# A change to a kernel

A Trainium2 kernel in raw Bass. Each change is traced through the code before it is run; then its result is given, and at the end why.

## The inputs

From the reference program:

~~~python
kernel_name = 'mk_xattn_ffn_d4_seqx_r4_5b1764'
~~~

The reference program's inputs, by name, type and shape:

~~~text
x: float32 [2, 1024, 256]
ctx_1024: float32 [2, 77, 256]
fside_Bx16xSxS2_0: float32 [2, 16, 1024, 77]
mask_SxS_bc0: bool [1024, 1024]
mask_BxS2_bf1: bool [2, 77]
mask_Bx1xSxS2_bk1: bool [2, 1, 1024, 77]
mask_Bx1xSxS2_ik1: int32 [2, 1, 1024, 77]
L0_xattn_Wq: float32 [256, 256]
L0_xattn_Wk: float32 [256, 256]
L0_xattn_Wv: float32 [256, 256]
L0_xattn_hist_W: float32 [256, 512]
L0_xattn_hist_b: float32 [512]
L0_xattn_hist_ln_g: float32 [512]
L0_xattn_hist_ln_b: float32 [512]
L0_xattn_ctx_W1: float32 [512, 128]
L0_xattn_ctx_b1: float32 [128]
L0_xattn_ctx_W2: float32 [128, 1]
L0_xattn_ctx_b2: float32 [1]
L0_xattn_kg_W1: float32 [512, 256]
L0_xattn_kg_b1: float32 [256]
L0_xattn_kg_ln_g: float32 [256]
L0_xattn_kg_ln_b: float32 [256]
L0_xattn_kg_W2: float32 [256, 144]
L0_xattn_kg_b2: float32 [144]
L0_xattn_proj_W: float32 [256, 256]
L0_xattn_proj_b: float32 [256]
L0_ffn_w_gate: float32 [768, 256]
L0_ffn_w_up: float32 [768, 256]
L0_ffn_w_down: float32 [256, 768]
L1_xattn_ln_x_g: float32 [256]
L1_xattn_ln_x_b: float32 [256]
L1_xattn_ln_l_g: float32 [256]
L1_xattn_ln_l_b: float32 [256]
L1_xattn_qn_g: float32 [64]
L1_xattn_kn_g: float32 [64]
L1_xattn_Wq: float32 [256, 1024]
L1_xattn_Wkv: float32 [256, 2048]
L1_xattn_Wout: float32 [1024, 256]
L1_xattn_bout: float32 [256]
L1_ffn_gate_w: float32 [256, 8]
L1_ffn_w1: float32 [8, 256, 1024]
L1_ffn_w2: float32 [8, 1024, 256]
L2_xattn_Wq: float32 [256, 256]
L2_xattn_bq: float32 [256]
L2_xattn_Wk: float32 [256, 256]
L2_xattn_bk: float32 [256]
L2_xattn_Wv: float32 [256, 256]
L2_xattn_bv: float32 [256]
L2_xattn_Wo: float32 [256, 256]
L2_xattn_bo: float32 [256]
L2_ffn_Wr: float32 [256, 8]
L2_ffn_br: float32 [8]
L2_ffn_W1: float32 [8, 256, 1024]
L2_ffn_b1: float32 [8, 1024]
L2_ffn_W2: float32 [8, 1024, 256]
L2_ffn_b2: float32 [8, 256]
L3_xattn_Wq: float32 [256, 256]
L3_xattn_bq: float32 [256]
L3_xattn_Wk: float32 [256, 256]
L3_xattn_bk: float32 [256]
L3_xattn_Wv: float32 [256, 256]
L3_xattn_bv: float32 [256]
L3_xattn_Wo: float32 [256, 256]
L3_xattn_bo: float32 [256]
L3_ffn_gate_w: float32 [256, 8]
L3_ffn_w1: float32 [8, 256, 1024]
L3_ffn_b1: float32 [8, 1024]
L3_ffn_w2: float32 [8, 1024, 256]
L3_ffn_b2: float32 [8, 256]
~~~

## The kernel

This version passes the check below. Parts that the changes do not touch are left out, as marked.

~~~python
from contextlib import ExitStack
import concourse.bass as bass
from concourse import mybir
ALU = mybir.AluOpType
ACT = mybir.ActivationFunctionType
F32 = mybir.dt.float32
BF16 = mybir.dt.bfloat16
U8 = mybir.dt.uint8
I32 = mybir.dt.int32
U32 = mybir.dt.uint32
AX_X = mybir.AxisListType.X
RMAX = bass.bass_isa.ReduceOp.max
P = 128
B, S, D = 2, 1024, 256
NCTX = 77
H = 16
HD = D // H
T = B * S
TILES = T // P
TPB = S // P
# ... lines 21 to 24 left out
def chain(eng, sem, base=0):
    done = [0]
    def step(ins):
        done[0] += 1
        ins.then_inc(sem, 1)
        eng.wait_ge(sem, base + done[0])
        return ins
    step.done = done
    return step
# ... lines 34 to 37 left out
    def sb(self, name, shape, dt=F32):
        return self.ctx.enter_context(self.nc.sbuf_tensor(f"{self.tag}_{name}", shape, dt))
    def ps(self, name, shape, dt=F32):
        return self.ctx.enter_context(self.nc.psum_tensor(f"{self.tag}_{name}", shape, dt))
    def sem(self, name):
        made = self.ctx.enter_context(self.nc.semaphore(f"{self.tag}_{name}"))
        self.sems.append(made)
        return made
# ... lines 46 to 61 left out
        st = Stage(nc, ctx, "set")
# ... lines 63 to 95 left out
def layernorm_stage(nc, env, tag, src, dst_tok=None, dst_T=None, ahead=None, ahead_pool=None):
    with ExitStack() as ctx:
        st = Stage(nc, ctx, tag)
        stats = st.sb("stats", [P, TILES, 6])
        mean, var, rstd = (st.sb(n, [P, TILES]) for n in ("mean", "var", "rstd"))
        RING = 4
# ... lines 102 to 106 left out
        both = dst_tok is not None and dst_T is not None
# ... lines 108 to 168 left out
        st = Stage(nc, ctx, tag)
# ... lines 170 to 212 left out
        st = Stage(nc, ctx, "fin")
# ... lines 214 to 221 left out
        sb = lambda name, shape, dt=F32: ctx.enter_context(nc.sbuf_tensor(name, shape, dt))
        self.x = sb("x_res", [P, TILES, D])
        self.ctx_tok = sb("ctx_tok", [P, B, D])
        self.ident = sb("ident", [P, P])
# ... lines 226 to 239 left out
        st = Stage(nc, ctx, tag)
        sb, ps, sem = st.sb, st.ps, st.sem
# ... lines 242 to 252 left out
        aw, one = sb("aw", [1, B, NCTX]), sb("one", [1, B])
# ... lines 254 to 406 left out
F16 = mybir.dt.float16
# ... lines 408 to 457 left out
def project_qkv(nc, env, st, ctx, w, kern_dram, q_dram, k_dram, near_dram, mixed_dram, v, spill, size, mask, other):
# ... lines 459 to 462 left out
    half = H // DC
# ... lines 464 to 466 left out
    near, diag, before = st.sb("near", [P, S]), st.sb("diag", [P, S]), st.sb("before", [P, S + 1])
# ... lines 468 to 472 left out
        st.sem(n) for n in ("loaded", "zeroed", "y_done", "y_evac", "v_done", "v_evac", "stored", "coef_loaded", "ones_set",
                            "ind_lower", "ind_made"))
    begun, mixed, mix_parts, crossed, spills, spill_done, spill_evac = (
        st.sem(n) for n in ("begun", "mixed", "mix_parts", "crossed", "spills", "spill_done", "spill_evac"))
    topped, reduced, scaled, sized, q_halved, q_split, q_stored, halved, split, before_zero = (
        st.sem(n) for n in ("topped", "reduced", "scaled", "sized", "q_halved", "q_split", "q_stored", "halved", "split",
                            "before_zero"))
    mix_stored = [st.sem(f"mix_stored{u}") for u in range(2)]
    given, after, worst = st.sb("given", [P, TPB, S], U8), st.sb("after", [P, TPB, S]), st.sb("worst", [P, 1])
    mask_loaded, after_ones, after_made, differs, found, told_sum, told = (
        st.sem(n) for n in ("mask_loaded", "after_ones", "after_made", "differs", "found", "told_sum", "told"))
# ... lines 484 to 490 left out
        for dst, src in ((wq, "Wq"), (wk, "Wk"), (wv, "Wv")):
# ... lines 492 to 591 left out
    def _(dve):
# ... lines 593 to 618 left out
        step = chain(dve, crossed)
# ... lines 620 to 631 left out
        for i, (b, c, a) in enumerate(mixes):
            row, keys = mix[:, i % 2, :], qk[:, 1, b, c]
# ... lines 634 to 656 left out
def causal_mask(nc, env, st, banks, near_dram, mixed_dram, v, spill, size, oT, sums):
    sb, sem = lambda n, *a: st.sb("tri_" + n, *a), lambda n: st.sem("tri_" + n)
    FEATS = TAP * HD
    TOP = (64, 96)
    ROWS2 = TOP[1] + 1
    BUFS = 4
    GROUP = 4
    PER_ROUND = 2 * GROUP
    ROUNDS = HEADS // PER_ROUND
    SUMS = GROUP * HD
    WIN = P + 1
    EDGES = 4
# ... lines 669 to 671 left out
    before = [sum(len(c) for c in chunks[:j]) for j in range(TPB + 1)]
    CHUNKS = before[-1]
    q11, q2 = sb("q11", [2 * FEATS, BUFS, S], F16), sb("q2", [ROWS2, BUFS, S], F16)
    k12, k1 = sb("k12", [2 * FEATS, BUFS, S], F16), sb("k1", [ROWS2, BUFS, S], F16)
    vg = sb("vg", [P, 2, GROUP, TPB, P])
    own, prev = sb("own", [P, WIN]), sb("prev", [P, WIN])
    later, ident_b, ident_h = sb("later", [P, P], BF16), sb("ident_b", [P, P], BF16), sb("ident_h", [P, P], F16)
    off = sb("off", [P, PER_ROUND, 3, TPB])
    edge, part = sb("edge", [P, EDGES, WIN], F16), sb("part", [P, 2, WIN])
    pT = sb("pT", [P, 2, 2, 512])
    ntop = sb("ntop", [P, TPB])
    top_rows = sb("top_rows", [P, TPB, ROWS2], F16)
# ... lines 684 to 688 left out
    filled, off_ready, edge_part, edge_made, scored, top_ready, split_part, split_ready = (
        sem(n) for n in ("filled", "off_ready", "edge_part", "edge_made", "scored", "top_ready", "split_part", "split_ready"))
    top_turned, top_placed, t_done, t_part, t_edged, exped, weighed, o_evac, tables = (
        sem(n) for n in ("top_turned", "top_placed", "t_done", "t_part", "t_edged", "exped", "weighed", "o_evac", "tables"))
    FILLS = 13
# ... lines 694 to 722 left out
        step = chain(pool, filled)
# ... lines 724 to 726 left out
        for row in TOP:
# ... lines 728 to 732 left out
        step(nc.gpsimd.affine_select(out=later[:], in_=later[:], compare_op=ALU.is_ge, fill=NEG, base=0, pattern=[[-1, P]],
                                     channel_multiplier=1))
# ... lines 735 to 757 left out
    def on_tensor(pe):
        def score(h, r, t):
            u, n, s = r % BUFS, order[t], TPB * h + t
            if t == 0:
                i = h // PER_ROUND if isinstance(h, int) else h_round[0]
                pe.wait_ge(staged[u], (96 * (PER_ROUND // BUFS)) * i + 96 * (r // BUFS + 1))
            if not (isinstance(s, int) and s < 2):
                pe.wait_ge(top_ready, s - 1)
            if t == 1:
                pe.wait_ge(top_placed, h)
            queries = slice(n * P, (n + 1) * P)
            first = max(n * P - 1, 0)
            for a in range(0, (n + 1) * P, 512):
                z = min(a + 512, (n + 1) * P)
                nc.tensor.matmul(s_ps(t)[:, a:z], q11[:, u, queries], k12[:, u, a:z], start=True, stop=z <= first)
            nc.tensor.matmul(s_ps(t)[:, n * P:(n + 1) * P], ident_b[:], later[:], start=False, stop=False)
            pe.wait_ge(edge_made, s + 1)
            for a in range(0, (n + 1) * P, 512):
                lo, hi = max(a, first), min(a + 512, (n + 1) * P)
                if lo < hi:
                    last = nc.tensor.matmul(s_ps(t)[:, lo:hi], ident_h[:], edge[:, t % EDGES, lo - (n * P - 1):hi - (n * P - 1)],
                                            start=False, stop=True)
            last.then_inc(scored, 1)
        def turn_top(h):
            pe.wait_ge(split_ready, h + 1)
            for n in range(TPB):
                last = nc.tensor.matmul(m_ps[0:ROWS2, n * P:(n + 1) * P], top_rows[:, n, :], ident_h[:], start=True, stop=True)
            last.then_inc(top_turned, 1)
        def by_keys(h, r, j):
            u = r % BUFS
            if j == 0:
                pe.wait_ge(top_placed, h + 1)
# ... lines 790 to 797 left out
            last.then_inc(t_done, 1)
# ... lines 799 to 811 left out
        pe.sem_inc(scored, EDGES)
        pe.wait_ge(filled, FILLS)
# ... lines 814 to 816 left out
        def body(i, last):
            for r in range(PER_ROUND):
                h = PER_ROUND * i + r
                more = not (last and r == PER_ROUND - 1)
                def ahead(t):
# ... lines 822 to 838 left out
    def on_vector(dve):
# ... lines 840 to 844 left out
        dve.wait_ge(filled, FILLS)
        def top(h, t):
            n, s = order[t], TPB * h + t
            dve.wait_ge(scored, s + 1 + EDGES)
            if t == 0:
                dve.wait_ge(split_ready, h)
            nc.vector.tensor_reduce(ntop[:, n:n + 1], s_ps(t)[:, 0:(n + 1) * P], AX_X, ALU.max, negate=True).then_inc(top_ready, 1)
        def split(h):
            hi, lo = (top_rows[:, :, row] for row in TOP)
            dve.wait_ge(top_ready, TPB * h + TPB)
            dve.wait_ge(top_turned, h)
            nc.vector.tensor_copy(hi, ntop[:]).then_inc(split_part, 1)
            dve.wait_ge(split_part, h + 1)
            nc.vector.tensor_tensor(lo, ntop[:], hi, ALU.subtract).then_inc(split_ready, 1)
        def take_off(h, r, j):
# ... lines 860 to 862 left out
            flat = t_ps.rearrange("p a n -> p (a n)")
# ... lines 864 to 866 left out
            dve.wait_ge(t_done, s + 1)
# ... lines 868 to 876 left out
        def body(i, last):
# ... lines 878 to 882 left out
            for r in range(PER_ROUND):
                h = PER_ROUND * i + r
                more = not (last and r == PER_ROUND - 1)
# ... lines 886 to 898 left out
    def on_scalar(act):
        nc.scalar.activation(ntop_dummy[:], env.eps[:], ACT.Exp).then_inc(tables, 1)
        act.wait_ge(tables, 1)
        act.wait_ge(filled, FILLS)
        act.sem_inc(exped, 1)
        def place_top(h, r):
            act.wait_ge(top_turned, h + 1)
            nc.scalar.copy(q2[TOP[0]:ROWS2, r % BUFS, :], m_ps[TOP[0]:ROWS2, :]).then_inc(top_placed, 1)
# ... lines 907 to 920 left out
        def keep(i, r, h):
            act.wait_ge(weighed, CHUNKS * h + (CHUNKS + 2))
            rows = slice(r // GROUP * SUMS, (r // GROUP + 1) * SUMS)
            for c in range(2):
                cols = slice(c * 512, (c + 1) * 512)
                for dst, src in ((oT, o_ps[0:SUMS, c, :]), (sums, o_ps[SUMS:P, c, :])):
                    nc.scalar.copy(dst[rows, bass.ds(i, 1), cols].rearrange("p z t -> p (z t)"), src).then_inc(o_evac, 1)
# ... lines 928 to 932 left out
def any_mask(nc, env, st, tag, banks, kern_dram, mask, q_dram, k_dram, v, oT, sums):
    o_dram = nc.dram_tensor(f"{tag}_o", [HEADS, HD, ROWS * WINDOWS], F32).ap()
    sb, sem = lambda n, *a: st.sb("any_" + n, *a), lambda n: st.sem("any_" + n)
    seen, gone = sb("seen", [P, WINDOWS, S], U8), sb("gone", [P, WINDOWS, S], U8)
# ... lines 937 to 949 left out
        sem(n) for n in ("mask_zero", "mask_loaded", "kern_loaded", "mask_ready", "down_made", "staged", "stored",
                         "gathered"))
    band_ready, scored, masked, summed, top_ready, exped, turned, t_evac, o_done, o_ready, padded, tables, taken, banded, band_parts, hidden, inv_ready, normed = (
        sem(n) for n in ("band_ready", "scored", "masked", "summed", "top_ready", "exped", "turned", "t_evac", "o_done",
                         "o_ready", "padded", "tables", "taken", "banded", "band_parts", "hidden", "inv_ready", "normed"))
    def on_sync(sp):
# ... lines 956 to 962 left out
        for dst, at, i, first, last in loads:
            sp.dma_start(dst[at:at + last - first, i, :], m[first:last, :]).then_inc(mask_loaded, 16)
        sp.dma_start(kern[:], kern_dram.rearrange("b (h k) -> (b h) k", h=H).partition_broadcast(P)).then_inc(kern_loaded, 16)
# ... lines 966 to 969 left out
        with sp.Fori(0, HEADS) as g:
            sp.wait_ge(scored, WINDOWS * g)
# ... lines 972 to 977 left out
        sp.dma_start(oT[:], o_dram.rearrange("(i h) d t -> (h d) i t", h=H // DC)[:, :, 0:S]).then_inc(gathered, 16)
# ... lines 979 to 989 left out
    def on_tensor(pe):
        with pe.Fori(0, HEADS) as g:
            pe.wait_ge(staged, 32 * g + 32)
            for i in range(WINDOWS):
# ... lines 994 to 998 left out
                last.then_inc(scored, 1)
# ... lines 1000 to 1015 left out
    def on_vector(dve):
# ... lines 1017 to 1021 left out
        with dve.Fori(0, HEADS) as g:
# ... lines 1023 to 1042 left out
            for i in range(WINDOWS):
                s = WINDOWS * g + i
                dve.wait_ge(scored, s + 1)
# ... lines 1046 to 1051 left out
                nc.vector.tensor_reduce(ntop[:], z[:], AX_X, ALU.max, negate=True).then_inc(top_ready, 1)
# ... lines 1053 to 1059 left out
    def on_scalar(act):
        nc.scalar.activation(total[:], env.eps[:], ACT.Exp).then_inc(tables, 1)
        act.wait_ge(tables, 1)
        with act.Fori(0, HEADS) as g:
            for i in range(WINDOWS):
                s = WINDOWS * g + i
                act.wait_ge(top_ready, s + 1)
# ... lines 1067 to 1111 left out
I = 768
IC = I // P
# ... lines 1114 to 1119 left out
CHUNKS = T // 512
# ... lines 1121 to 1123 left out
        st = Stage(nc, ctx, tag)
# ... lines 1125 to 1139 left out
def quant_weights(nc, env, st, ctx, raw, raw_loaded, wT, wdT):
# ... lines 1141 to 1145 left out
    part = lambda k: raw[:, k * IC * D:(k + 1) * IC * D]
# ... lines 1147 to 1158 left out
    flat = [wT[:, 0].rearrange("p c i -> p (c i)"), wT[:, 1].rearrange("p c i -> p (c i)"), wdT[:].rearrange("p c d -> p (c d)")]
    @block.vector
    def _(dve):
        step = chain(dve, linked)
# ... lines 1163 to 1180 left out
    def _(act):
        for n in range(len(pieces) // 4):
# ... lines 1183 to 1185 left out
            nc.scalar.copy(flat[k][:, at0:at0 + 512], t_ps[:, n % 2, :]).then_inc(evacuated, 1)
def quant_unit(nc, env, st, ctx, xnT, wT, wdT, load_next):
    sb, ps, sem = st.sb, st.ps, st.sem
# ... lines 1189 to 1193 left out
    both = sb("both", [P, 2])
    rnd = sb("rnd", [P, 1])
    h_ps = [ps("h_ps0", [P, T]), ps("h_ps1", [P, T])]
    rnd_set, linked, top_ready, reduced, scale_ready, x_ready = (
        sem(n) for n in ("rnd_set", "linked", "top_ready", "reduced", "scale_ready", "x_ready"))
    h_done, up_evac, gate_evac, topped, g_lifted, g_whole, sig_ready, sig_lifted, sig_whole, gs_ready = (
        sem(n) for n in ("h_done", "up_evac", "gate_evac", "topped", "g_lifted", "g_whole", "sig_ready", "sig_lifted", "sig_whole",
                         "gs_ready"))
    u_lifted, u_whole, gs_lifted, gs_whole, o_ready, o_lifted, o_whole, y_done, added = (
        sem(n) for n in ("u_lifted", "u_whole", "gs_lifted", "gs_whole", "o_ready", "o_lifted", "o_whole", "y_done", "added"))
# ... lines 1204 to 1212 left out
    def _(pool):
        nc.gpsimd.memset(rnd[:], ROUND).then_inc(rnd_set, 1)
        for k in range(5):
            pool.wait_ge(top_ready, k + 1)
            nc.gpsimd.partition_all_reduce(col(amax, k), col(top, k), P, RMAX).then_inc(reduced, 1)
# ... lines 1218 to 1239 left out
    def largest(buf, k, o, done):
        nc.vector.tensor_reduce(tops[:, k - 1, o:o + 1], buf[:, o, :], AX_X, ALU.max, apply_absolute_value=True).then_inc(done, 1)
# ... lines 1242 to 1258 left out
    def _(dve):
        step = chain(dve, linked)
        def send(k, done, count):
            dve.wait_ge(done, count)
            nc.vector.tensor_reduce(col(top, k), tops[:, k - 1, :], AX_X, ALU.max).then_inc(top_ready, 1)
        def scales(k):
            dve.wait_ge(reduced, k + 1)
# ... lines 1266 to 1268 left out
        nc.vector.tensor_reduce(col(top, X), xnT[:].rearrange("p c t -> p (c t)"), AX_X, ALU.max,
                                apply_absolute_value=True).then_inc(top_ready, 1)
        scales(X)
        for n in range(CHUNKS):
            part = xnT[:, :, n * 512:(n + 1) * 512]
            step(nc.vector.tensor_scalar(part, part, col(inv, X), ROUND, ALU.mult, ALU.add))
            step(nc.vector.tensor_scalar(part, part, -ROUND, -QA - 1.0, ALU.add, ALU.max))
            nc.vector.tensor_scalar(part, part, QA, col(scale, X), ALU.min, ALU.mult).then_inc(x_ready, 1)
# ... lines 1277 to 1311 left out
        for n in range(CHUNKS):
            part = gate[:, :, n * 512:(n + 1) * 512]
            dve.wait_ge(o_lifted, n + 1)
            nc.vector.tensor_scalar(part, part, -ROUND, QA, ALU.add, ALU.min).then_inc(o_whole, 1)
# ... lines 1316 to 1324 left out
    def _(act):
        act.wait_ge(rnd_set, 1)
        def lift(buf, k, done):
            nc.scalar.activation(buf, buf, ACT.Identity, bias=rnd[:, 0:1], scale=col(inv, k)).then_inc(done, 1)
# ... lines 1329 to 1349 left out
DH = 64
INNER = H * DH
PAIRS = INNER // P
KT = TPB + 1
KEYS = S + NCTX
KPAD = KT * P
# ... lines 1356 to 1358 left out
class LatentWeights:
    def __init__(self, nc, ctx, args, name):
        st = Stage(nc, ctx, "lw")
        self.wq, self.wkv = st.sb("wq", [P, DC, INNER]), st.sb("wkv", [P, DC, 2 * INNER])
        self.loaded = st.sem("loaded")
        self.sources = ((self.wkv, args[f"{name}_Wkv"]), (self.wq, args[f"{name}_Wq"]))
# ... lines 1365 to 1370 stand in the diff
        st = Stage(nc, ctx, tag)
        sb = st.sb
        p = {n: sb(n, s) for n, s in (("mean", [P, TILES + B]), ("rstd", [P, TILES + B]), ("affine", [P, 4, DC]), ("gain", [P, 1]),
                                       ("gmax", [P, 1]), ("hide_key", [P, B]), ("v_scale", [P, 1]), ("y_scale", [P, 1]))}
        p["wq"], p["wkv"] = weights.wq, weights.wkv
# ... lines 1376 to 1381 stand in the diff
                sti = Stage(nc, inner, f"{tag}b{b}")
                qT, kT = sti.sb("qT", [P, 2, PAIRS, S], F16), sti.sb("kT", [P, 2, PAIRS, KEYS], F16)
                v = sti.sb("v", [P, KT, H, 2 * DH], F16)
                with ExitStack() as deep:
                    latent_project(nc, env, Stage(nc, deep, f"{tag}p{b}"), deep, b, p, qT, kT, v)
                with ExitStack() as deep:
                    latent_attend(nc, env, Stage(nc, deep, f"{tag}a{b}"), deep, b, p, qT, kT, v)
                with ExitStack() as deep:
                    latent_emit(nc, env, Stage(nc, deep, f"{tag}o{b}"), deep, w, b, p, qT)
def latent_norms(nc, env, outer, tag, args, w, p, weights):
    with ExitStack() as ctx:
        st = Stage(nc, ctx, tag + "n")
        stats = st.sb("stats", [P, TILES + B, 6])
        var = st.sb("var", [P, TILES + B])
        mask_in = st.sb("mask_in", [P, B, NCTX], U8)
        wout = st.sb("wout", [P, PAIRS, D])
# ... lines 1398 to 1405 stand in the diff
        block = ctx.enter_context(nc.Block())
        @block.sync
        def _(sp):
            sp.dma_start(wout[:], w("Wout").rearrange("(c p) n -> p c n", p=P)).then_inc(out_loaded, 16)
            for k, n in enumerate(("ln_l_g", "ln_x_g", "ln_l_b", "ln_x_b")):
                sp.dma_start(p["affine"][:, k, :], w(n).rearrange("(c p) -> p c", p=P), allow_slow_non_contiguous=True).then_inc(loaded, 16)
            for i, n in enumerate(("qn_g", "kn_g")):
                sp.dma_start(gains[:, i, :], w(n).partition_broadcast(P)).then_inc(loaded, 16)
            for half in range(2):
                rows = slice(half * DH, (half + 1) * DH)
# ... lines 1416 to 1419 left out
            sp.dma_start(hidden_key[0:NCTX], args["mask_BxS2_bf1"].rearrange("b k -> k b"), allow_slow_non_contiguous=True).then_inc(loaded, 16)
            sp.wait_ge(loaded, 192)
            sp.wait_ge(out_loaded, 16)
            sp.wait_ge(weights, 32)
# ... lines 1424 to 1432 stand in the diff
            step(nc.vector.memset(stats[:, TILES:, :], 0.0))
            with dve.Fori(0, TILES // UNROLL) as i:
                for u in range(UNROLL):
                    t = UNROLL * i + u
# ... lines 1437 to 1440 left out
            for k in range(2):
                nc.vector.tensor_reduce(top[:, k:k + 1], p["affine"][:, 2 * k:2 * k + 2, :].rearrange("p a c -> p (a c)"), AX_X, ALU.max,
                                        apply_absolute_value=True).then_inc(topped, 1)
# ... lines 1444 to 1448 left out
            nc.vector.tensor_reduce(top[:, 3:4], wout[:].rearrange("p c n -> p (c n)"), AX_X, ALU.max,
                                    apply_absolute_value=True).then_inc(topped, 1)
            dve.wait_ge(counted, TILES + B + DC)
            nc.vector.tensor_tensor(top[:, 2:3], scale[:, 0:1], scale[:, 1:2], ALU.max).then_inc(topped, 1)
            merge_stats(nc, step, p["mean"][:], var[:], stats, D)
            latents, context = slice(0, TILES), slice(TILES, TILES + B)
# ... lines 1455 to 1469 left out
            dve.wait_ge(reduced, 1)
# ... lines 1471 to 1474 left out
            nc.vector.tensor_scalar(out_scale, out_scale, HALF_TOP, None, ALU.mult).then_inc(down_ready, 1)
# ... lines 1476 to 1481 left out
            dve.wait_ge(wo_halved, 1)
            nc.vector.scalar_tensor_tensor(p["wo"][:, 1], wout[:], out_scale, p["wo"][:, 0], ALU.mult, ALU.subtract).then_inc(wo_split, 1)
            dve.wait_ge(wo_split, 1)
        @block.scalar
        def _(act):
            act.wait_ge(var_ready, 2)
            nc.scalar.activation(p["rstd"][:], var[:], ACT.Sqrt).then_inc(std_ready, 1)
            act.wait_ge(down_ready, 1)
            nc.scalar.activation(p["wo"][:, 0], wout[:], ACT.Identity, scale=scale[:, 1:2]).then_inc(wo_halved, 1)
def latent_project(nc, env, st, ctx, b, p, qT, kT, v):
    sb, ps, sem = st.sb, st.ps, st.sem
# ... lines 1493 to 1501 left out
        sem(n) for n in ("normed", "x_turned", "x_evac", "q_done", "k_done", "v_done", "v_halved", "v_split"))
    squared, summed, rooted, floored, inv_ready, scaled, turned, evacuated, table_loaded, halved = (
        sem(n) for n in ("squared", "summed", "rooted", "floored", "inv_ready", "scaled", "turned", "evacuated", "table_loaded", "halved"))
    block = ctx.enter_context(nc.Block())
    g0 = b * TPB
    LAST = TPB
# ... lines 1508 to 1522 left out
    def _(dve):
        def normalise(n, u, reuse):
# ... lines 1525 to 1527 left out
            if rows == P:
                src, col = tile_of(env.x, n + g0), bass.ds(n + g0, 1)
            else:
                src, col = env.ctx_tok[0:rows, b, :], slice(TILES + b, TILES + b + 1)
# ... lines 1532 to 1540 left out
        def scale(n):
# ... lines 1542 to 1548 left out
            for k in sides:
                if not (isinstance(n, int) and n == 0):
                    dve.wait_ge(turned, 4 * n + (2 * k - 2))
                src = (q_ps, k_ps)[k]
                nc.vector.tensor_tensor(qk[0:rows, k, :].rearrange("p (h d) -> p h d", h=H),
                                        src[0:rows, :].rearrange("p (h d) -> p h d", h=H),
                                        rn[0:rows, k, :].unsqueeze(2).to_broadcast([rows, H, DH]), ALU.mult).then_inc(scaled, 1)
        def rest(n, k):
            rows = rows_of(n)
            for half in range(2):
                dve.wait_ge(halved, 2 * side_at(n, k) + (half + 1))
                src = t_ps[:, half * 512:(half + 1) * 512].rearrange("p (c t) -> p c t", c=4)[:, :, 0:rows]
                hi, lo = ((qT, kT)[k][:, i, half * 4:(half + 1) * 4, bass.ds(n * P, rows)] for i in range(2))
                if k == 0:
                    nc.vector.tensor_tensor(lo, src, hi, ALU.subtract).then_inc(evacuated, 1)
                else:
                    nc.vector.scalar_tensor_tensor(lo, src, p["gain"][:, 0:1], hi, ALU.mult, ALU.subtract).then_inc(evacuated, 1)
# ... lines 1566 to 1569 left out
        def work(n, u):
            more = not (isinstance(n, int) and n == LAST)
# ... lines 1572 to 1592 left out
    def _(act):
# ... lines 1594 to 1611 left out
        def root(n):
# ... lines 1613 to 1616 left out
            src, dst = (ss[0:rows], rn[0:rows]) if len(sides_of(n)) == 2 else (ss[0:rows, 1, :], rn[0:rows, 1, :])
            nc.scalar.activation(dst, src, ACT.Sqrt, scale=1.0 / DH).then_inc(rooted, 1)
# ... lines 1619 to 1621 left out
        def halve(n, k):
            rows = rows_of(n)
            for half in range(2):
                act.wait_ge(turned, 2 * side_at(n, k) + (half + 1))
                dst = (qT, kT)[k][:, 0, half * 4:(half + 1) * 4, bass.ds(n * P, rows)]
                nc.scalar.activation(dst, t_ps[:, half * 512:(half + 1) * 512].rearrange("p (c t) -> p c t", c=4)[:, :, 0:rows],
                                     ACT.Identity, scale=1.0 if k == 0 else p["gain"][:, 0:1]).then_inc(halved, 1)
        def work(n, u):
            more = not (isinstance(n, int) and n == LAST)
# ... lines 1631 to 1651 left out
    def _(pe):
# ... lines 1653 to 1680 left out
        def turn_side(n, k):
            rows = rows_of(n)
            pe.wait_ge(scaled, side_at(n, k) + 1)
            for half in range(2):
                if not (isinstance(n, int) and n == 0 and k == 0):
                    pe.wait_ge(evacuated, 2 * side_at(n, k) + (half - 1))
                for c in range(4 * half, 4 * half + 4):
                    last = nc.tensor.transpose(t_ps[:, c * P:c * P + rows], qk[0:rows, k, c * P:(c + 1) * P],
                                               env.ident[0:rows, 0:rows])
                last.then_inc(turned, 1)
        def work(n, u):
            more = not (isinstance(n, int) and n == LAST)
            for k in range(2):
                if more and k in sides_of(n + 1):
# ... lines 1695 to 1697 left out
                if more and k == 0:
# ... lines 1699 to 1701 left out
            if more:
# ... lines 1703 to 1705 left out
            queries_or_keys(0, 0, k, False)
        turn_x(1, 1, True)
        values(0, 0, 0, False)
        values(0, 0, 1, True)
# ... lines 1710 to 1729 stand in the diff
    by_tile = o_ps[:, :, 0:PER_BANK * VW].rearrange("p b (n d) -> p b n d", d=VW)
    scores = lambda h, n: s_ps[:, 0:KEYS] if not (isinstance(h, int) and h == 0 and n % 2) else (
        banks[:, 0:3, :].rearrange("p a n -> p (a n)")[:, 0:KEYS])
    ntop_of = lambda h: mix[:, 0:QT] if isinstance(h, int) and h == 0 else s_ps[:, 3 * 512 - QT:]
    through = lambda h, n: QT * h + n if not (isinstance(h, int) and h == 0) else max(n - 1, 0)
# ... lines 1735 to 1742 stand in the diff
    block = ctx.enter_context(nc.Block())
    def pairs(eng, body):
        body(0, True, False)
        with eng.Fori(1, HEAD_PAIRS - 1) as i:
            body(i, False, False)
        body(HEAD_PAIRS - 1, False, True)
    def out_heads(i, u, part):
        return qT[:, part, bass.ds(i, 1), :].rearrange("p a (n d) -> p (a n) d", n=QT)[:, :, u * DH:(u + 1) * DH]
# ... lines 1751 to 1754 left out
            eng.wait_ge(rounded_dve, ON_DVE * h + (j - sum(a < j for a in BY_ACT) + 1))
    @block.sync
    def _(sp):
        def stage(i, u, reuse):
# ... lines 1759 to 1769 stand in the diff
            for part in range(2):
                cols = slice(part * DH, (part + 1) * DH)
                sp.dma_start(vh[:, u, 0:TPB, part, 0:DH], v[:, 0:TPB, head, cols].rearrange("p t a d -> p t (a d)")).then_inc(v_staged[u], 16)
                sp.dma_start(vh[0:NCTX, u, TPB, part, 0:DH], v[0:NCTX, TPB, head, cols].rearrange("p a d -> p (a d)")).then_inc(v_staged[u], 16)
        for u in range(2):
            stage(0, u, False)
        with sp.Fori(1, HEAD_PAIRS) as i:
            for u in range(2):
# ... lines 1778 to 1790 stand in the diff
            wait_rounded(pool, h, j)
            pool.wait_ge(lo_used, g + 1)
            nc.gpsimd.tensor_tensor(p_lo[0:rows, slot, :], p32[0:rows, slot, :], p_hi[0:rows, slot, :], ALU.subtract).then_inc(rested, 1)
        def body(i, first, last):
            for u in range(2):
                for j in range(KT):
                    rest(2 * i + u, u, j)
        pairs(pool, body)
    @block.tensor
# ... lines 1800 to 1806 stand in the diff
            for g in range(3):
                cols = slice(g * 512, min((g + 1) * 512, KEYS))
                nc.tensor.matmul(scores(h, n)[:, cols], q11[:, u, rows], k12[:, u, cols], start=True, stop=g < 2)
            nc.tensor.matmul(scores(h, n)[:, S:KEYS], ident_b[:], p["hide"][:, b, :], start=False, stop=True).then_inc(scored, 1)
        def turn_top(h):
            pe.wait_ge(split_ready, h + 1)
            for n in range(QT):
                last = nc.tensor.matmul(s_ps[0:ROWS2, n * P:(n + 1) * P], top_rows[:, n, :], ident[:], start=True, stop=True)
            last.then_inc(top_turned, 1)
        def by_keys(h, u, j, begun):
            rows = rows_of(j)
            keys = slice(j * P, j * P + rows)
            if j == 0:
                pe.wait_ge(top_placed, h + 1)
            for c in range(2):
                if begun:
                    pe.wait_ge(exped, EXPS * h + (2 * j + c - 1))
                cols = slice(c * 512, (c + 1) * 512)
                nc.tensor.matmul(t_ps[0:rows, c, :], k12[:, u, keys], q11[:, u, cols], start=True, stop=False)
                nc.tensor.matmul(t_ps[0:rows, c, :], k1[:, u, keys], q2[:, u, cols], start=False, stop=True).then_inc(t_done, 1)
        def weigh(weights, h, u, j, parts, used):
            rows, slot = rows_of(j), slot_of(u, j)
            for n in range(QT):
                bank, at = n // PER_BANK, n % PER_BANK * VW
                for part in parts:
                    wide = VW if part == 0 else DH
                    last = nc.tensor.matmul(o_ps[:, bank, at:at + wide], weights[0:rows, slot, n * P:(n + 1) * P],
                                            vh[0:rows, u, j, part, 0:wide],
                                            start=len(parts) > 1 and part == 0 and j == 0 and n % PER_BANK == 0,
                                            stop=len(parts) == 1 and j == KT - 1 and n % PER_BANK == PER_BANK - 1)
# ... lines 1837 to 1841 left out
            wait_rounded(pe, h, j)
            weigh(p_hi, h, u, j, (0, 1), hi_used)
        def weigh_lo(h, u, j):
            pe.wait_ge(rested, KT * h + (j + 1 + RING))
# ... lines 1846 to 1865 stand in the diff
                        by_keys(h + 1, 1 - u, 0, True)
# ... lines 1867 to 1872 stand in the diff
                    for n in ahead[1:]:
# ... lines 1874 to 1886 stand in the diff
                dve.wait_ge(split_ready, h)
            nc.vector.tensor_reduce(ntop_of(h)[:, n:n + 1], scores(h, n), AX_X, ALU.max, negate=True).then_inc(top_ready, 1)
        def split(h):
            hi, lo = (top_rows[:, :, r] for r in TOP)
            dve.wait_ge(top_ready, QT * h + QT)
            dve.wait_ge(top_turned, h)
            nc.vector.tensor_copy(hi, ntop_of(h)).then_inc(split_part, 1)
            dve.wait_ge(split_part, h + 1)
            nc.vector.tensor_tensor(lo, ntop_of(h), hi, ALU.subtract).then_inc(split_ready, 1)
        def round_off(h, u, j):
            g, slot, rows = KT * h + j, slot_of(u, j), rows_of(j)
# ... lines 1898 to 1901 left out
        def level(h):
            dve.wait_ge(lo_used, KT * h + (KT + RING))
            dve.wait_ge(o_split, h)
            nc.vector.reciprocal(inv[:], by_tile[:, :, :, DH]).then_inc(inverted, 1)
            dve.wait_ge(inverted, h + 1)
            nc.vector.tensor_tensor(mix.rearrange("p (b n d) -> p b n d", b=2, d=DH), by_tile[:, :, :, 0:DH],
                                    inv[:].unsqueeze(3).to_broadcast([P, 2, PER_BANK, DH]), ALU.mult).then_inc(levelled, 1)
        def out_rest(h, i, u):
            dve.wait_ge(o_halved, h + 1)
            nc.vector.tensor_tensor(out_heads(i, u, 1), mix.rearrange("p (n d) -> p n d", d=DH), out_heads(i, u, 0),
                                    ALU.subtract).then_inc(o_split, 1)
# ... lines 1913 to 1919 stand in the diff
                more = not (last and u == 1)
# ... lines 1921 to 1933 stand in the diff
        level(H - 1)
        out_rest(H - 1, HEAD_PAIRS - 1, 1)
        dve.wait_ge(o_split, H)
    @block.scalar
# ... lines 1938 to 1944 stand in the diff
        def round_off(h, u, j):
            g, slot, rows = KT * h + j, slot_of(u, j), rows_of(j)
            act.wait_ge(exped, 2 * g + 2)
            act.wait_ge(hi_used, g + 1)
            nc.scalar.copy(p_hi[0:rows, slot, :], p32[0:rows, slot, :]).then_inc(rounded_act, 1)
        def out_halve(h, i, u):
            act.wait_ge(levelled, h + 1)
            nc.scalar.copy(out_heads(i, u, 0), mix.rearrange("p (n d) -> p n d", d=DH)).then_inc(o_halved, 1)
        place_top(0, 0)
        def body(i, first, last):
            for u in range(2):
                h = 2 * i + u
                for j in range(KT):
                    rows, slot, g = rows_of(j), slot_of(u, j), KT * h + j
                    act.wait_ge(rested, g + 1)
                    for c in range(2):
                        act.wait_ge(t_done, EXPS * h + (2 * j + c + 1))
# ... lines 1962 to 1973 stand in the diff
    oT = st.sb("oT", [P, 2, 2, PAIRS, P], F16)
    bout = st.sb("bout", [P, D])
    t_ps, y_ps = st.ps("t_ps", [P, 2, 2, PAIRS * P], F16), st.ps("y_ps", [P, 4, 512])
    loaded, turned, hi_evac, lo_evac, y_done, biased, added = (
        st.sem(n) for n in ("loaded", "turned", "hi_evac", "lo_evac", "y_done", "biased", "added"))
# ... lines 1979 to 1990 left out
    def _(pe):
        def turn(n):
# ... lines 1993 to 1995 left out
            for part in range(2):
                for i in range(PAIRS):
                    last = nc.tensor.transpose(t_ps[:, n % 2, part, i * P:(i + 1) * P], o16[:, part, i, n * P:(n + 1) * P], p["ident"][:])
# ... lines 1999 to 2043 left out
        st = Stage(nc, ctx, tag)
# ... lines 2045 to 2091 left out
        st.sem(n) for n in ("lg_done", "shifted", "exped", "hot_ready", "counted", "linked", "slot_ready"))
# ... lines 2093 to 2130 left out
        step = chain(dve, linked)
# ... lines 2132 to 2185 left out
        st.sem(n) for n in ("x_turned", "x_evac", "h_done", "h_evac", "h_turned", "hT_evac", "y_done", "y_evac"))
# ... lines 2187 to 2326 left out
def cross_attention_stage(nc, env, tag, args, name, mask, side, hides):
    w = lambda n: args[f"{name}_{n}"]
    with ExitStack() as ctx:
        st = Stage(nc, ctx, tag)
        qT, kbd = st.sb("qT", [P, DC, T]), st.sb("kbd", [P, DC, B, H // DC * NCTX])
# ... lines 2332 to 2338 left out
def cross_operands(nc, env, st, ctx, w, mask, hides, qT, kbd, v, neg):
    sb, ps, sem = st.sb, st.ps, st.sem
    half = H // DC
# ... lines 2342 to 2347 left out
    ctxT, kT = sb("ctxT", [P, DC, B * NCTX]), sb("kT", [P, DC, B * NCTX])
    q_ps, c_ps, k_ps, v_ps = ps("q_ps", [P, 4, 512]), ps("c_ps", [P, 512]), ps("k_ps", [P, 512]), ps("v_ps", [P, 512])
    kv_loaded, q_loaded, mask_loaded, ones_set, ind_lower, ind_made, bqs_ready, neg_ready = (
        sem(n) for n in ("kv_loaded", "q_loaded", "mask_loaded", "ones_set", "ind_lower", "ind_made", "bqs_ready", "neg_ready"))
    ctx_turned, ctx_evac, k_done, k_ready, kbd_ready, v_done, v_ready, q_done, q_evac = (
        sem(n) for n in ("ctx_turned", "ctx_evac", "k_done", "k_ready", "kbd_ready", "v_done", "v_ready", "q_done", "q_evac"))
# ... lines 2354 to 2435 left out
def cross_attend(nc, env, st, ctx, side, qT, kbd, v, neg, out):
    sb, ps, sem = st.sb, st.ps, st.sem
    half = H // DC
# ... lines 2439 to 2446 left out
    scored, biased, z_part, z_added, top_ready, shifted, exped = (
        sem(n) for n in ("scored", "biased", "z_part", "z_added", "top_ready", "shifted", "exped"))
    summed, inv_ready, p_turned, p_evac, weighed, normed, table_loaded = (
        sem(n) for n in ("summed", "inv_ready", "p_turned", "p_evac", "weighed", "normed", "table_loaded"))
# ... lines 2451 to 2469 left out
    def _(sp):
        def load(b, g, u):
            if not (isinstance(g, int) and g < 2):
                sp.wait_ge(scored, g - 1)
            sp.dma_start(q[:, u], qT[:, :, bass.ds(g * P, P)]).then_inc(q_placed[u], 16)
# ... lines 2475 to 2480 left out
    def _(pool):
        def hide(g, u):
            bt = by_head(bias[:, u, :])
            pool.wait_ge(side_loaded[u], of_buffer(g, u))
            nc.gpsimd.tensor_tensor(bt, bt, spread(neg[:, bass.ds(g, 1), :], [P, H, NCTX]), ALU.add).then_inc(biased, 1)
        def shift(g, u):
            zt = by_head(z[:, u, :])
            pool.wait_ge(top_ready, g + 1)
            nc.gpsimd.tensor_tensor(zt, zt, spread(top[:, u, :].unsqueeze(2), [P, H, NCTX]), ALU.subtract).then_inc(shifted, 1)
# ... lines 2490 to 2501 left out
    def _(pe):
        def score(b, g, u):
            pe.wait_ge(q_placed[u], of_buffer(g, u))
            pe.wait_ge(z_added, g + AHEAD)
            for k, heads in enumerate(BANK_HEADS):
                for c in range(DC):
                    mine = [h for h in heads if h // half == c]
                    if mine:
                        at = (mine[0] - heads[0]) * NCTX
                        last = nc.tensor.matmul(s_ps[:, k, at:at + len(mine) * NCTX], q[:, u, c, :],
                                                kbd[:, c, b, (mine[0] % half) * NCTX:(mine[-1] % half + 1) * NCTX],
                                                start=True, stop=True)
            last.then_inc(scored, 1)
# ... lines 2515 to 2535 left out
    def _(dve):
        def attend(b, g, u):
            dve.wait_ge(scored, g + 1)
# ... lines 2539 to 2541 left out
            for k, heads in enumerate(BANK_HEADS):
                n, cols = len(heads), slice(heads[0] * NCTX, (heads[-1] + 1) * NCTX)
# ... lines 2544 to 2548 left out
            nc.vector.tensor_reduce(top[:, u, :], by_head(z[:, u, :]), AX_X, ALU.max).then_inc(top_ready, 1)
        def normalise(b, g, u):
# ... lines 2551 to 2557 left out
            nc.vector.tensor_tensor(by_head(tile_of(out, g)), by_head(o_ps[:, u, 0:D]),
                                    spread(inv[:, u, :].unsqueeze(2), [P, H, HD]), ALU.mult).then_inc(normed, 1)
# ... lines 2560 to 2586 left out
        st = Stage(nc, ctx, tag)
# ... lines 2588 to 2606 left out
    above, same = st.sb("above", [P, TILES, E, E]), st.sb("same", [P, TILES, E, E])
# ... lines 2608 to 2611 left out
        st.sem(n) for n in ("loaded", "ones_set", "lower_made", "lg_done", "shifted", "exped", "linked", "gate_ready",
                            "g_turned", "gT_ready", "y_done", "added"))
# ... lines 2614 to 2655 left out
        step = chain(dve, linked)
# ... lines 2657 to 2680 left out
def gated_experts(nc, env, st, ctx, xnT, gate, load_raw, raw_loaded, raw1, raw2, b1):
    CHUNK = 512
    CHUNKS = T // CHUNK
# ... lines 2684 to 2686 left out
    RING = 4
# ... lines 2688 to 2697 left out
    x_halved, x_split, topped, reduced, sized, w_halved, w_split = (
        st.sem(n) for n in ("x_halved", "x_split", "topped", "reduced", "sized", "w_halved", "w_split"))
    h_done, h_halved, h_split, y_done, y_added, table_loaded = (
        st.sem(n) for n in ("h_done", "h_halved", "h_split", "y_done", "y_added", "table_loaded"))
# ... lines 2702 to 2712 left out
    def _(sp):
        def pair(i, last):
# ... lines 2715 to 2726 left out
    def _(pe):
# ... lines 2728 to 2749 left out
        def pair(i, last):
# ... lines 2751 to 2766 left out
    def _(act):
        nc.scalar.activation(h32[:, 0, 0:1], env.eps[:], ACT.Relu).then_inc(table_loaded, 1)
        act.wait_ge(table_loaded, 1)
        for n in range(CHUNKS):
            cols = slice(n * CHUNK, (n + 1) * CHUNK)
# ... lines 2772 to 2785 left out
        def pair(i, last):
            for k in range(STEPS):
                v, n, s = after(i, k)
                more = not last or k < CHUNKS
# ... lines 2790 to 2801 left out
    def _(dve):
# ... lines 2803 to 2839 left out
        def pair(i, last):
            for k in range(STEPS):
                v, n, s = after(i, k)
                more = not last or k < CHUNKS
# ... lines 2844 to 2857 left out
        for n in range(CHUNKS):
            cols = slice(n * CHUNK, (n + 1) * CHUNK)
# ... lines 2860 to 2872 left out
        env = Env(nc, ctx)
# ... lines 2874 to 2900 left out
~~~

## The check

Each version is built for the chip and then run in the instruction-level simulator with its race detector on. The run must end, and the outputs must be finite and agree with the reference within bounds. A version can fail by a data race, a semaphore race, a deadlock, NaN or inf, wrong values, a read of memory that it has not written, or a refusal by the build. The simulator fills memory that was never written with NaN and refuses most reads of bytes that still belong to an earlier tile. The race detector takes semaphore waits and drains, with what follows from them, as order. Queue order serves between TensorE's matmuls and transposes, except in the row-tile case below; on another engine it does not order a compute instruction's write after an earlier compute instruction's read, whatever the distance. It also counts as data races, when nothing orders them, two engines on one PSUM bank and 32-partition quadrant, reads included; two matmuls from different row tiles of one tiling mode into one bank and quadrant; and two Pool instructions in which different Q7 cores both read or both write the same 16 partitions, the cores being counted from each operand's start partition. A wait on an engine's compute instruction covers its earlier compute instructions. Most reads of SBUF or PSUM bytes last written under another tensor's name are refused, padding included.

## Change 1, to the kernel above

~~~diff
--- before.py
+++ after.py
@@ -1365,6 +1365,8 @@
     def load(self, sp):
         for buf, src in self.sources:
             sp.dma_start(buf[:], src.rearrange("(c p) n -> p c n", p=P)).then_inc(self.loaded, 16)
+TOPS = (DH, DH + 32)
+SLOTS = 2
 def latent_attention_stage(nc, env, tag, args, name, weights):
     w = lambda n: args[f"{name}_{n}"]
     with ExitStack() as ctx:
@@ -1376,6 +1378,8 @@
         p["hide"] = sb("hide", [P, B, NCTX], BF16)
         p["ident"] = sb("ident16", [P, P], F16)
         p["wo"] = sb("wo16", [P, 2, PAIRS, D], F16)
+        p["ident_b"], p["top_rows"] = sb("ident_b", [P, P], BF16), sb("top_rows", [P, TPB, TOPS[1] + 1], F16)
+        p["k1"], p["vh"] = sb("k1", [TOPS[1] + 1, SLOTS, KEYS], F16), sb("vh", [P, 2, KT, 2, DH + 2], F16)
         latent_norms(nc, env, st, tag, args, w, p, weights.loaded)
         for b in range(B):
             with ExitStack() as inner:
@@ -1398,8 +1402,8 @@
         top, amax, scale = st.sb("top", [P, 4]), st.sb("amax", [P, 4]), st.sb("scale", [P, 3])
         loaded, out_loaded, counted, linked, var_ready, std_ready = (
             st.sem(n) for n in ("loaded", "out_loaded", "counted", "linked", "var_ready", "std_ready"))
-        topped, reduced, down_ready, wo_halved, wo_split, ident_made = (
-            st.sem(n) for n in ("topped", "reduced", "down_ready", "wo_halved", "wo_split", "ident_made"))
+        topped, reduced, down_ready, wo_halved, wo_split, filled = (
+            st.sem(n) for n in ("topped", "reduced", "down_ready", "wo_halved", "wo_split", "filled"))
         gains, small = st.sb("gains", [P, 2, DH]), st.sb("small", [P, 1])
         hidden_key = st.sb("hidden_key", [P, B], U8)
         key_zero = st.sem("key_zero")
@@ -1424,9 +1428,17 @@
         @block.gpsimd
         def _(pool):
             nc.gpsimd.memset(hidden_key[:], 0.0).then_inc(key_zero, 1)
-            nc.gpsimd.tensor_copy(p["ident"][:], env.ident[:]).then_inc(ident_made, 1)
+            nc.gpsimd.tensor_copy(p["ident"][:], env.ident[:]).then_inc(filled, 1)
+            nc.gpsimd.tensor_copy(p["ident_b"][:], env.ident[:]).then_inc(filled, 1)
+            nc.gpsimd.memset(p["top_rows"][:], 0.0).then_inc(filled, 1)
+            nc.gpsimd.memset(p["vh"][:, :, :, 0, DH:DH + 1], 1.0).then_inc(filled, 1)
             pool.wait_ge(topped, 4)
             nc.gpsimd.partition_all_reduce(amax[:], top[:], P, RMAX).then_inc(reduced, 1)
+            nc.gpsimd.memset(p["k1"][DH:], 0.0).then_inc(filled, 1)
+            pool.wait_ge(filled, 5)
+            for row in TOPS:
+                nc.gpsimd.memset(p["k1"][row:row + 1], 1.0).then_inc(filled, 1)
+            pool.wait_ge(filled, 7)
         @block.vector
         def _(dve):
             step = chain(dve, linked)
@@ -1710,20 +1722,18 @@
         tiles(pe, work)
 def latent_attend(nc, env, st, ctx, b, p, qT, kT, v):
     sb, ps, sem = st.sb, st.ps, st.sem
-    TOP = (DH, DH + 32)
+    TOP = TOPS
     ROWS2 = TOP[1] + 1
     QT = TPB
-    EXPS, HEAD_PAIRS, FILLS, RING = 2 * KT, H // 2, 6, 3
+    EXPS, HEAD_PAIRS, RING = 2 * KT, H // 2, 3
     VW = DH + 1
     PER_BANK = 4
     BY_ACT = (1, 3, 5, 7)
     ON_DVE = KT - len(BY_ACT)
-    q11, q2 = sb("q11", [P, 2, S], F16), sb("q2", [ROWS2, 2, S], F16)
-    k12, k1 = sb("k12", [P, 2, KEYS], F16), sb("k1", [ROWS2, 2, KEYS], F16)
-    vh = sb("vh", [P, 2, KT, 2, VW + 1], F16)
+    q11, q2 = sb("q11", [P, SLOTS, S], F16), sb("q2", [ROWS2, SLOTS, S], F16)
+    k12, k1, vh = sb("k12", [P, SLOTS, KEYS], F16), p["k1"], p["vh"]
     p32, p_hi, p_lo = sb("p32", [P, RING, S]), sb("p_hi", [P, RING, S], F16), sb("p_lo", [P, RING, S], F16)
-    ident, ident_b = p["ident"], sb("ident_b", [P, P], BF16)
-    top_rows = sb("top_rows", [P, QT, ROWS2], F16)
+    ident, ident_b, top_rows = p["ident"], p["ident_b"], p["top_rows"]
     inv = sb("inv", [P, 2, PER_BANK])
     s_ps, banks = ps("s_ps", [P, 3 * 512]), ps("banks", [P, 5, 512])
     t_ps, o_ps, mix = banks[:, 0:2, :], banks[:, 2:4, :], banks[:, 4, :]
@@ -1735,8 +1745,8 @@
     rows_of = lambda j: P if j < TPB else NCTX
     slot_of = lambda u, j: (u * KT + j) % RING
     qk_staged, v_staged = ([sem(f"{n}_staged{u}") for u in range(2)] for n in ("qk", "v"))
-    filled, scored, top_ready, split_part, split_ready, top_turned, top_placed = (
-        sem(n) for n in ("filled", "scored", "top_ready", "split_part", "split_ready", "top_turned", "top_placed"))
+    scored, top_ready, split_part, split_ready, top_turned, top_placed = (
+        sem(n) for n in ("scored", "top_ready", "split_part", "split_ready", "top_turned", "top_placed"))
     t_done, exped, rounded_dve, rounded_act, rested, hi_used, lo_used, table_loaded = (
         sem(n) for n in ("t_done", "exped", "rounded_dve", "rounded_act", "rested", "hi_used", "lo_used", "table_loaded"))
     inverted, levelled, o_halved, o_split = (sem(n) for n in ("inverted", "levelled", "o_halved", "o_split"))
@@ -1759,11 +1769,14 @@
             h = 2 * i + u
             half, pair = slice(u * DH, (u + 1) * DH), bass.ds(i, 1)
             flat = lambda ap: ap.rearrange("p a n -> p (a n)")
-            if reuse:
-                sp.wait_ge(t_done, EXPS * h - EXPS)
-            for dst, src in ((q11[0:DH, u], qT[half, 0, pair]), (q11[DH:P, u], qT[half, 0, pair]), (q2[0:DH, u], qT[half, 1, pair]),
-                             (k12[0:DH, u], kT[half, 0, pair]), (k12[DH:P, u], kT[half, 1, pair]), (k1[0:DH, u], kT[half, 0, pair])):
-                sp.dma_start(dst, flat(src)).then_inc(qk_staged[u], 16)
+            early = KT - 2
+            for cols, done in ((slice(0, early * P), 2 * early), (slice(early * P, KEYS), EXPS)):
+                if reuse:
+                    sp.wait_ge(t_done, EXPS * h - 2 * EXPS + done)
+                for dst, part in ((k12[0:DH, u, cols], 0), (k12[DH:P, u, cols], 1), (k1[0:DH, u, cols], 0)):
+                    sp.dma_start(dst, flat(kT[half, part, pair, cols])).then_inc(qk_staged[u], 16)
+            for dst, part in ((q11[0:DH, u], 0), (q11[DH:P, u], 0), (q2[0:DH, u], 1)):
+                sp.dma_start(dst, flat(qT[half, part, pair])).then_inc(qk_staged[u], 16)
             if reuse:
                 sp.wait_ge(lo_used, KT * h - KT + RING)
             head = bass.ds(h, 1)
@@ -1778,13 +1791,6 @@
                 stage(i, u, True)
     @block.gpsimd
     def _(pool):
-        step = chain(pool, filled)
-        step(nc.gpsimd.memset(k1[DH:ROWS2], 0.0))
-        for row in TOP:
-            step(nc.gpsimd.memset(k1[row:row + 1], 1.0))
-        step(nc.gpsimd.memset(vh[:, :, :, 0, DH:VW], 1.0))
-        step(nc.gpsimd.memset(top_rows[:], 0.0))
-        step(nc.gpsimd.tensor_copy(ident_b[:], env.ident[:]))
         pool.sem_inc(rested, RING)
         def rest(h, u, j):
             g, slot, rows = KT * h + j, slot_of(u, j), rows_of(j)
@@ -1800,7 +1806,7 @@
     def _(pe):
         def score(h, i, u, n):
             if n == 0:
-                pe.wait_ge(qk_staged[u], 96 * i + 96)
+                pe.wait_ge(qk_staged[u], 144 * i + 144)
                 pe.wait_ge(top_placed, h)
             pe.wait_ge(top_ready, through(h, n))
             rows = slice(n * P, (n + 1) * P)
@@ -1846,20 +1852,20 @@
             weigh(p_lo, h, u, j, (0,), lo_used)
         pe.sem_inc(hi_used, RING)
         pe.sem_inc(lo_used, RING)
-        pe.wait_ge(filled, FILLS)
         for n in range(QT):
             score(0, 0, 0, n)
         turn_top(0)
         by_keys(0, 0, 0, False)
-        beside = {0: (0,), 1: (1,), 2: (2,), 3: (3, 4), 4: (5,), 5: (6,), 6: (7,)}
+        beside = {0: (0,), 1: (1,), 2: (2,), 3: (3, 4), 4: (5,), 5: (6, 7)}
         def body(i, first, last):
             for u in range(2):
                 h = 2 * i + u
                 more = not (last and u == 1)
                 for j in range(KT):
                     ahead = beside.get(j, ()) if more else ()
-                    for n in ahead[0:1]:
-                        score(h + 1, i + u, 1 - u, n)
+                    if j:
+                        for n in ahead[0:1]:
+                            score(h + 1, i + u, 1 - u, n)
                     if j < KT - 1:
                         by_keys(h, u, j + 1, True)
                     elif more:
@@ -1867,6 +1873,8 @@
                     if j == 0:
                         if not (first and u == 0):
                             weigh_lo(h - 1, 1 - u, KT - 1)
+                        for n in ahead:
+                            score(h + 1, i + u, 1 - u, n)
                         continue
                     if j == 1:
                         weigh_hi(h, i, u, 0)
@@ -1874,13 +1882,12 @@
                         score(h + 1, i + u, 1 - u, n)
                     weigh_hi(h, i, u, j)
                     weigh_lo(h, u, j - 1)
-                    if more and j == KT - 2:
+                    if more and j == KT - 3:
                         turn_top(h + 1)
         pairs(pe, body)
         weigh_lo(H - 1, 1, KT - 1)
     @block.vector
     def _(dve):
-        dve.wait_ge(filled, FILLS)
         def top(h, n):
             dve.wait_ge(scored, QT * h + (n + 1))
             if n == 0:
@@ -1913,7 +1920,7 @@
         for n in range(QT):
             top(0, n)
         split(0)
-        beside = {0: (0,), 1: (1,), 2: (2,), 3: (3, 4), 4: (5,), 5: (6,), 6: (7,)}
+        beside = {0: (0,), 1: (1,), 2: (2,), 3: (3, 4), 4: (5,), 5: (6, 7)}
         def body(i, first, last):
             for u in range(2):
                 h = 2 * i + u
@@ -1921,13 +1928,13 @@
                 for j in range(KT):
                     if j == 1 and not (first and u == 0):
                         level(h - 1)
+                    if more and j == KT - 3:
+                        split(h + 1)
                     if j not in BY_ACT:
                         round_off(h, u, j)
                     if more:
                         for n in beside.get(j, ()):
                             top(h + 1, n)
-                        if j == KT - 2:
-                            split(h + 1)
                     if j == 5 and not (first and u == 0):
                         out_rest(h - 1, i + (u - 1), 1 - u)
         pairs(dve, body)
@@ -1938,7 +1945,6 @@
     def _(act):
         nc.scalar.activation(inv[:, 0, 0:1], env.eps[:], ACT.Exp).then_inc(table_loaded, 1)
         act.wait_ge(table_loaded, 1)
-        act.wait_ge(filled, FILLS)
         def place_top(h, u):
             act.wait_ge(top_turned, h + 1)
             nc.scalar.copy(q2[TOP[0]:ROWS2, u, :], s_ps[TOP[0]:ROWS2, 0:S]).then_inc(top_placed, 1)
@@ -1962,12 +1968,12 @@
                         bias = p["hide_key"][0:rows, b:b + 1] if j == TPB else 0.0
                         nc.scalar.activation(p32[0:rows, slot, c * 512:(c + 1) * 512], t_ps[0:rows, c, :], ACT.Exp, bias=bias,
                                              scale=p["gmax"][0:rows, 0:1]).then_inc(exped, 1)
+                    if j == KT - 2 and not (last and u == 1):
+                        place_top(h + 1, 1 - u)
                     if j in BY_ACT:
                         round_off(h, u, j)
                     if j == 2 and not (first and u == 0):
                         out_halve(h - 1, i + (u - 1), 1 - u)
-                    if j == KT - 1 and not (last and u == 1):
-                        place_top(h + 1, 1 - u)
         pairs(act, body)
         out_halve(H - 1, HEAD_PAIRS - 1, 1)
 def latent_emit(nc, env, st, ctx, w, b, p, o16):
~~~

### Trace

1. The hunks, in order.
- `TOPS = (64, 96)` and `SLOTS = 2` become module constants.
- `ident_b`, `top_rows`, `k1` and `vh` are allocated in `latent_attention_stage`, so they live through `latent_norms` and all three inner stages.
- `ident_made` becomes `filled` in `latent_norms`.
- Pool in `latent_norms` gains the seven fills, on `filled`.
- `latent_attend` takes the four buffers from `p`; `FILLS` and its `filled` go.
- `stage` issues 9 DMAs on `qk_staged[u]`, with two `t_done` waits.
- The Pool fill block of `latent_attend` is removed.
- `score` waits on `144 * i + 144`.
- PE: the `filled` wait goes, `beside` changes, `score(h+1, 0)` moves behind `weigh_lo`, `turn_top` moves to j = 6.
- DVE: the `filled` wait goes, `beside` changes, `split` moves to the head of j = 6.
- ACT: the `filled` wait goes, `place_top` moves to j = 7.

Constants: KT = 9, EXPS = 18, QT = 8, KEYS = 1101, `early` = 7.

2. Space. Bytes per partition of the hoisted buffers: `ident_b` 256, `top_rows` 8·97·2 = 1552, `k1` 2·1101·2 = 4404, `vh` 2·9·2·66·2 = 4752, together 10964. In `latent_attend` the total is unchanged. In `latent_project` they are extra. Visible there: `x_res` 16384, `ctx_tok` 2048, `wq` 8192, `wkv` 16384 (DC = D/P = 2 taken), `wo16` 8192, `qT` 32768, `kT` 35232, `v` 36864, about 156 KB, and 167 KB with the new ones. The project's own buffers are in lines left out, so the total cannot be formed. `latent_attend` adds `q11`, `q2`, `k12` (12596) and `p32`, `p_hi`, `p_lo` (24576) on the same base and fits. `latent_emit` adds `oT` at 16384.

3. Pool fills. `filled` counts: `ident` 1, `ident_b` 2, `top_rows` 3, `vh` 4, `k1[DH:]` 5. `pool.wait_ge(filled, 5)` then orders the row memsets after the zeroing of partitions 64..96. The two row memsets give 6 and 7, met by `wait_ge(filled, 7)`. All increments come from one engine. `k1[DH:]` is rows 64..96, as the old `k1[DH:ROWS2]`.

4. Do the fills now overlap without the `chain` waits? The check counts two Pool instructions where different cores both read or both write the same 16 partitions, cores counted from each operand's start partition. Unwaited runs:
- `hidden_key`, `ident`, `ident_b`, `top_rows`, `vh`: every operand starts at partition 0, so core k meets partitions 16k..16k+15 in each. The two reads of `env.ident` agree in the same way.
- After `wait_ge(filled, 5)`: `k1[64:65]` and `k1[96:97]`, both core 0, on different partition groups.
- `partition_all_reduce(amax[:], top[:], P, RMAX)` followed at once by `memset(p["k1"][DH:], 0.0)`.

5. The last pair. The memset's output starts at partition 64, so core 0 writes 64..79, core 1 writes 80..95, core 2 writes 96. `amax[:]` starts at partition 0, so 64..79 belong to core 4, 80..95 to core 5, 96..111 to core 6. Both instructions write these groups, with different cores. Is there a wait between them? The reduce increments `reduced`, which only DVE waits on (`dve.wait_ge(reduced, 1)`); Pool issues the memset with no wait. The Trainium skill, GPSIMD Engine Reference, states that consecutive Pool instructions are no barrier between Q7 cores: a core starts the next instruction when its own share is done.

6. The earlier fills against that memset. `memset(p["top_rows"][:])` and `memset(p["vh"]...)` write all 128 partitions, 64..79 by core 4. Between them and the `k1` memset stands only `pool.wait_ge(topped, 4)`, whose increments are DVE's, and no printed DVE line waits on `filled`. `key_zero` covers at most the first memset. The first Pool wait on its own work is `wait_ge(filled, 5)`, after the `k1` memset. The tensors differ, yet the check's rule is worded by 16-partition group, not by byte. The removed block had a `step` wait after every fill, the `k1` memset coming first. By that wording the pair is a data race, present on every schedule.

7. Removed `filled` waits. PE and DVE readers now sit in later blocks; `wait_ge(filled, 7)` holds Pool until all fills land. The block-end code is in lines left out. For b = 1 the buffers persist: DMAs write `k1[0:DH]` and `vh[..., 0:DH]`, `split` writes columns 64 and 96 of `top_rows`, so the ones and zeros survive. Names match between writer and reader.

8. Staging waits. `by_keys(h, j)` takes `t_done` to 18h + 2j + 2. For slot reuse at h = 2: the first wait is 36 − 36 + 14 = 14, head 0 through j = 6, keys 0..895, which equals `slice(0, 896)`. The second is 18, all of head 0. At h = 15: 248 is head 13 through j = 6, and 252 ends head 13. The scores of head h − 2 precede those matmuls in PE's queue, and matmuls complete in order. The `q11` and `q2` DMAs follow the second wait. Nine DMAs give 144 per stage, matching `144 * i + 144`; the next stage of that slot needs PE progress past this wait.

9. Can `score(h+1, 0)` block on staging? The stage of h + 1 needs `t_done` ≥ 18h, the end of `by_keys(h−1, 8)`, issued at (h−1, j = 7). It also follows the previous stage's `lo_used` wait, 9(h−1) + 3, met by `weigh_lo(h−2, 8)` at (h−1, j = 0). Both precede in PE order.

10. Score, top and split cycle. PE at j = 5 issues score 6, `by_keys(6)`, score 7 (needs top 6), `weigh_hi(5)`. DVE at j = 5 runs tops 6 and 7, then `out_rest`, needing ACT's `out_halve` from j = 2. At j = 6 DVE runs `split(h+1)`: `top_ready` ≥ 8h + 16 is reached after top 7. PE's `turn_top` at the end of j = 6 follows `weigh_hi(6)`, needing DVE `round_off(6)`, which follows `split` and needs the exps of j = 6 from `by_keys(6)`, already issued. ACT at j = 7 needs `by_keys(7)`, issued before `turn_top`; `place_top` then waits on `top_turned`. PE at j = 7 needs ACT's `round_off(7)`, behind `place_top`, already released. At j = 3, DVE's tops 3 and 4 precede `round_off(4)`, needed by PE only at j = 4. No cycle appears.

11. Moved `place_top`. It writes `q2[64:97, 1-u]`, last read by `by_keys(h−1)`, covered by `top_turned` from a later matmul. It reads `s_ps` banks 0 and 1 while DVE touches bank 2 only in `top` and `split`, finished before `split_ready`. `score(h+2, 0)` waits on `top_placed` ≥ h + 2 and `split_ready` is behind that. `turn_top` overwrites scores only after top 7, through `split_ready`.

12. Weighing. The rescheduled attention loop closes on counts and order. The space of `latent_project` is open but has visible room. The fault found is the unwaited `memset(p["k1"][DH:], 0.0)` beside Pool writes that start at partition 0; it is met in `latent_norms`, ahead of everything else changed. If the rule needed shared bytes the version would pass, but as worded it needs only shared partitions. The forecast is a data race.

Verdict before the run: it fails with a data race (chance of passing: 36 in 100).

### Result

The version failed with a data race.

~~~text
RaceCondition: Serialization hazard (Pool instruction with Q7 core 4 writing SBUF partitions 64-79 then Pool instruction with Q7 core 0 writing SBUF partitions 64-79): the earlier instruction is Pool instruction #848 and engine Pool is only synchronized with Pool instructions through #843 when the current instruction issues; two Q7 cores both reading, or both writing, the same 16 SBUF partitions at the same time can corrupt data and hang the Pool engine (seen on trn2 hardware). Make the Pool engine wait for the earlier instruction's completion before it issues the current one.
Earlier instruction:
I-9491 :  PL PartitionAllReduce wait:S[ltn_topped]>=4 out=[dt.float32@ltn_amax_set:[[4, 128], [1, 4]]] in=[dt.float32@ltn_top_set:[[4, 128], [1, 4]]] isa_opcode=240 verify=True op_name=PartitionAllReduce _channels=128 _reduce_op=ReduceOp.max  update:S[ltn_reduced]++1
Current instruction:
I-9492 :  PL Memset out=[dt.float16@lt_k1_set+140928:[[2202, 33], [1, 2202]]] mode=Const constant=0  update:S[ltn_filled]++1
~~~

## Trying a fix

Step 5 found this: Pool #848 is the `amax` reduce, core 4 on 64-79; the `lt_k1_set` memset puts core 0 there, with Pool covered only through #843. Pool must wait on `reduced` before that memset; waiting on the reduce also covers the earlier fills of step 6.

~~~diff
--- before.py
+++ after.py
@@ -1435,4 +1435,5 @@
             pool.wait_ge(topped, 4)
             nc.gpsimd.partition_all_reduce(amax[:], top[:], P, RMAX).then_inc(reduced, 1)
+            pool.wait_ge(reduced, 1)
             nc.gpsimd.memset(p["k1"][DH:], 0.0).then_inc(filled, 1)
             pool.wait_ge(filled, 5)
~~~

The wait makes the reduce and the Pool fills before it complete before core 0 touches partitions 64-79. `reduced` reaches 1 from the reduce alone, already issued, so the wait adds no cycle and no count changes. The row memsets still follow `wait_ge(filled, 5)`. The remaining risk is a fault in the rescheduled attention loop that this race hid; steps 8 to 11 close its counts and order. Chance of passing: 87 in 100.

The patched version passed the check.

The run confirms that `pool.wait_ge(reduced, 1)` cures the fault, in the simulator only; the patched version was not run on a chip. It does not test the covering of the earlier fills alone. The patch gives up overlap between cores of the reduce and the `k1` memset, and keeps the whole change. Widening `p["k1"][DH:]` to `p["k1"][:]` would align the cores instead, untested. That `reduced` has no other increment rests on left-out lines.

## Why change 1 failed

The rule comes from the message and the check: two Q7 cores must not both read, or both write, one group of 16 partitions in two Pool instructions when nothing orders them, whatever the tensors. Before the change the reduce ended its Pool block, and the `k1` memset opened another, followed by a `step` wait. The message says such overlap can corrupt data and hang Pool, and that this was seen on trn2 hardware.

The trace in hindsight. Step 5 decided it. Step 2 is false in "`oT` at 16384": 2·2·8·128 F16 elements are 8192 bytes. Step 1 is false in "gains the seven fills": the `ident` copy was already there under `ident_made`, so Pool gains six fills and `filled` counts seven. The result settles step 12's doubt: shared partitions suffice, without shared bytes. The build accepted the space that step 2 left open with DC = 2 assumed. Step 6's second pair, the `top_rows` and `vh` fills against the `k1` memset, is ordered in the patched version by the wait on the later reduce. Step 5's "only DVE waits on" and step 7's block-end order rested on left-out lines. The patched version keeps the attention loop, which agrees with steps 7 to 11 in the simulator only.

To carry over. When Pool fills are moved into another block or lose their `chain` waits, list the start partition of each operand of neighbouring Pool instructions. Where two writes, or two reads, put different cores on the same 16 partitions because their operands start at different partitions, look for a wait that orders the later instruction after the earlier one's completion, even across different tensors. A wait on a Pool compute instruction issued between the two serves as well.
